# Finer head normalisation and output projection, a later route schedule, later expert-weight loads, and pad-row stores split over two queues

A Trainium2 kernel in raw Bass, reviewed for correctness before it was run.

## The reference

~~~python
import numpy as np
import jax
import jax.numpy as jnp
def _softmax(x, axis=-1):
    return jax.nn.softmax(x, axis=axis)
def _gelu(x):
    return jax.nn.gelu(x, approximate=True)
def _silu(x):
    return jax.nn.silu(x)
def _sigmoid(x):
    return jax.nn.sigmoid(x)
def _layernorm(x, axis=-1, eps=1e-05):
    m = jnp.mean(x, axis=axis, keepdims=True)
    v = jnp.var(x, axis=axis, keepdims=True)
    return (x - m) / jnp.sqrt(v + eps)
def _scatter_add(tgt, idx, src, axis=0):
    return tgt.at[idx].add(src)
def _segment_sum(src, seg, n):
    return jax.ops.segment_sum(src, seg, n)
kernel_name = 'mk_seq_preln_d1_jaxref_r8_678c91'
def setup_inputs(seed: int=0):
    np.random.seed(seed)
    _w = jnp.asarray
    def _L0_attn_setup():
        import jax, jax.numpy as jnp
        import numpy as np
        N_HEAD = 16
        PAGE_SIZE = 32
        ROPE_THETA = 10000.0
        def _rope_tables(T, D, dtype):
            inv = 1.0 / ROPE_THETA ** (np.arange(0, D, 2, dtype=np.float32) / D)
            ang = np.outer(np.arange(T, dtype=np.float32), inv)
            return (jnp.asarray(np.cos(ang), dtype), jnp.asarray(np.sin(ang), dtype))
        def _apply_rope(x, cos, sin):
            x1 = x[..., 0::2]
            x2 = x[..., 1::2]
            c = cos[None, :, None, :]
            s = sin[None, :, None, :]
            out = jnp.stack([x1 * c - x2 * s, x1 * s + x2 * c], axis=-1)
            return out.reshape(x.shape)
        key = jax.random.key(seed)
        ks = jax.random.split(key, 6)
        B, T, E = (2, 256, 128)
        L = E // 2
        sc = lambda fan: 1.0 / np.sqrt(fan)
        return {'x': jax.random.normal(ks[0], (B, T, E), jnp.float32), 'wq': jax.random.normal(ks[1], (E, E), jnp.float32) * sc(E), 'w_down': jax.random.normal(ks[2], (E, L), jnp.float32) * sc(E), 'wk_up': jax.random.normal(ks[3], (L, E), jnp.float32) * sc(L), 'wv_up': jax.random.normal(ks[4], (L, E), jnp.float32) * sc(L), 'wo': jax.random.normal(ks[5], (E, E), jnp.float32) * sc(E)}
    _L0_attn_in = _L0_attn_setup()
    def _L0_ffn_setup():
        import jax, jax.numpy as jnp
        import numpy as np
        TOP_K = 2
        NUM_EXPERTS = 8
        DIM = 128
        HIDDEN = 352
        BS, SLEN = (2, 128)
        def _grouped_ffn(x, w1, w2, w3, counts):
            num_experts = w1.shape[0]
            ends = jnp.cumsum(counts)
            starts = ends - counts
            t = jnp.arange(x.shape[0])
            out = jnp.zeros((x.shape[0], w2.shape[-1]), x.dtype)
            for e in range(num_experts):
                m = ((t >= starts[e]) & (t < ends[e])).astype(x.dtype)[:, None]
                xe = x * m
                h = jax.nn.silu(xe @ w1[e]) * (xe @ w3[e])
                out = out + h @ w2[e] * m
            return out
        key = jax.random.key(seed)
        k = jax.random.split(key, 5)
        std = 0.02
        return {'x': jax.random.normal(k[0], (BS, SLEN, DIM), jnp.float32), 'gate_w': jax.random.normal(k[1], (NUM_EXPERTS, DIM), jnp.float32) * std, 'expert_bias': jnp.zeros((NUM_EXPERTS,), jnp.float32), 'w1': jax.random.normal(k[2], (NUM_EXPERTS, DIM, HIDDEN), jnp.float32) * std, 'w2': jax.random.normal(k[3], (NUM_EXPERTS, HIDDEN, DIM), jnp.float32) * std, 'w3': jax.random.normal(k[4], (NUM_EXPERTS, DIM, HIDDEN), jnp.float32) * std}
    _L0_ffn_in = _L0_ffn_setup()
    _d = {'L0_attn_x': _L0_attn_in['x'], 'L0_attn_wq': _L0_attn_in['wq'], 'L0_attn_w_down': _L0_attn_in['w_down'], 'L0_attn_wk_up': _L0_attn_in['wk_up'], 'L0_attn_wv_up': _L0_attn_in['wv_up'], 'L0_attn_wo': _L0_attn_in['wo'], 'L0_ffn_gate_w': _L0_ffn_in['gate_w'], 'L0_ffn_expert_bias': _L0_ffn_in['expert_bias'], 'L0_ffn_w1': _L0_ffn_in['w1'], 'L0_ffn_w2': _L0_ffn_in['w2'], 'L0_ffn_w3': _L0_ffn_in['w3']}
    _x0 = _d['L0_attn_x']
    _d['L0_attn_x'] = jax.random.normal(jax.random.fold_in(jax.random.key(seed), 1), (4, 512, 128), dtype=_x0.dtype)
    del _x0
    return _d
def reference(L0_attn_x, L0_attn_wq, L0_attn_w_down, L0_attn_wk_up, L0_attn_wv_up, L0_attn_wo, L0_ffn_gate_w, L0_ffn_expert_bias, L0_ffn_w1, L0_ffn_w2, L0_ffn_w3):
    def _L0_attn_ref(x, wq, w_down, wk_up, wv_up, wo):
        import jax, jax.numpy as jnp
        import numpy as np
        N_HEAD = 16
        PAGE_SIZE = 32
        ROPE_THETA = 10000.0
        def _rope_tables(T, D, dtype):
            inv = 1.0 / ROPE_THETA ** (np.arange(0, D, 2, dtype=np.float32) / D)
            ang = np.outer(np.arange(T, dtype=np.float32), inv)
            return (jnp.asarray(np.cos(ang), dtype), jnp.asarray(np.sin(ang), dtype))
        def _apply_rope(x, cos, sin):
            x1 = x[..., 0::2]
            x2 = x[..., 1::2]
            c = cos[None, :, None, :]
            s = sin[None, :, None, :]
            out = jnp.stack([x1 * c - x2 * s, x1 * s + x2 * c], axis=-1)
            return out.reshape(x.shape)
        B, T, E = x.shape
        H = N_HEAD
        D = E // H
        q = (x @ wq).reshape(B, T, H, D)
        lat = x @ w_down
        k = (lat @ wk_up).reshape(B, T, H, D)
        v = (lat @ wv_up).reshape(B, T, H, D)
        cos, sin = _rope_tables(T, D, x.dtype)
        q = _apply_rope(q, cos, sin)
        k = _apply_rope(k, cos, sin)
        scale = 1.0 / jnp.sqrt(jnp.asarray(D, x.dtype))
        scores = jnp.einsum('bqhd,bkhd->bhqk', q, k) * scale
        pages = jnp.arange(T) // PAGE_SIZE
        allowed = pages[None, :] <= pages[:, None]
        scores = jnp.where(allowed[None, None], scores, jnp.finfo(scores.dtype).min)
        attn = jax.nn.softmax(scores, axis=-1)
        out = jnp.einsum('bhqk,bkhd->bqhd', attn, v).reshape(B, T, E)
        return out @ wo
    def _L0_ffn_ref(x, gate_w, expert_bias, w1, w2, w3):
        import jax, jax.numpy as jnp
        import numpy as np
        TOP_K = 2
        NUM_EXPERTS = 8
        DIM = 128
        HIDDEN = 352
        BS, SLEN = (2, 128)
        def _grouped_ffn(x, w1, w2, w3, counts):
            num_experts = w1.shape[0]
            ends = jnp.cumsum(counts)
            starts = ends - counts
            t = jnp.arange(x.shape[0])
            out = jnp.zeros((x.shape[0], w2.shape[-1]), x.dtype)
            for e in range(num_experts):
                m = ((t >= starts[e]) & (t < ends[e])).astype(x.dtype)[:, None]
                xe = x * m
                h = jax.nn.silu(xe @ w1[e]) * (xe @ w3[e])
                out = out + h @ w2[e] * m
            return out
        bs, slen, dim = x.shape
        num_experts = gate_w.shape[0]
        xf = x.reshape(bs * slen, dim)
        scores = jax.nn.softmax((xf @ gate_w.T).astype(jnp.float32), axis=-1)
        _, sel = jax.lax.top_k(scores + expert_bias, TOP_K)
        top_scores = jnp.take_along_axis(scores, sel, axis=1).reshape(-1)
        sel_flat = sel.reshape(-1)
        counts = jnp.zeros((num_experts,), jnp.int32).at[sel_flat].add(1)
        order = jnp.argsort(sel_flat, stable=True)
        top_scores_sorted = top_scores[order]
        token_idx = order // TOP_K
        routed = xf[token_idx] * top_scores_sorted[:, None].astype(xf.dtype)
        routed_out = _grouped_ffn(routed, w1, w2, w3, counts)
        out = jnp.zeros_like(xf).at[token_idx].add(routed_out)
        return out.reshape(bs, slen, dim)
    x = L0_attn_x
    x = x + _L0_attn_ref(_layernorm(x, axis=-1), L0_attn_wq, L0_attn_w_down, L0_attn_wk_up, L0_attn_wv_up, L0_attn_wo)
    x = x + _L0_ffn_ref(_layernorm(x, axis=-1), L0_ffn_gate_w, L0_ffn_expert_bias, L0_ffn_w1, L0_ffn_w2, L0_ffn_w3)
    return x
_drawn_inputs = setup_inputs
def setup_inputs(seed=0):
    import zlib
    import numpy as np
    out = dict(_drawn_inputs(seed))
    spreads = {'L0_ffn_expert_bias': (0.0, 0.8)}
    factors = {'L0_ffn_gate_w': 8.0, 'L0_ffn_w1': 8.0, 'L0_ffn_w2': 8.0, 'L0_ffn_w3': 8.0}
    for name, (base, spread) in spreads.items():
        noise = np.random.default_rng([zlib.crc32(name.encode()), seed]).standard_normal(out[name].shape)
        drawn = base * np.exp(spread * noise) if base else spread * noise
        out[name] = jnp.asarray(drawn.astype(out[name].dtype))
    for name, factor in factors.items():
        out[name] = (out[name] * factor).astype(out[name].dtype)
    return out
~~~

## The kernel before

This version passed the check below.

Parts that the change does not touch are left out, as marked.

~~~python
from contextlib import ExitStack
import numpy as np
import concourse.bass as bass
from concourse import mybir
F32 = mybir.dt.float32
BF16 = mybir.dt.bfloat16
U32 = mybir.dt.uint32
I32 = mybir.dt.int32
ALU = mybir.AluOpType
ACT = mybir.ActivationFunctionType
AXX = mybir.AxisListType.X
P = 128
NB, T, E = 4, 512, 128
H = 16
D = E // H
L = E // 2
PAGE = 32
NPAGE = T // PAGE
QT = T // P
NT = NB * QT
EPS = 1e-5
SCALE = 1.0 / float(np.sqrt(D))
PARTS = 3
MASK_ROW = PARTS * PARTS * D
SHIFT_ROW = MASK_ROW + NPAGE
ROWS = SHIFT_ROW + PARTS
BIG = 2.0 ** 126
SR = PARTS * H * QT // 2
HG = 4
NHG = H // HG
AUG = 32
NE, HID = 8, 352
HJ = [(0, 128), (128, 128), (256, 96)]
REGION = NB * T + P
NBLK = -(-(2 * NB * T + NE * (P - 1)) // P)
NBLK += -NBLK % 4
NQ = NBLK // 4
ROW = E + 1
NOWHERE = 1 << 20
MAX_UNITS = ([(3, h, 1) for h in range(H)] + [(2, h, 1) for h in range(H)]
             + [(1, h, 2) for h in range(0, H, 2)] + [(0, h, 4) for h in range(0, H, 4)])
NMU = len(MAX_UNITS)
NG = NHG * QT
NPAIR = 2 * NG
def constants():
# ... lines 46 to 59 left out
    return {
# ... lines 61 to 66 left out
        "c_expert": np.tile(np.stack([np.arange(NE), REGION * np.arange(NE)]).astype(np.float32), (P, 1, 1)),
# ... lines 68 to 74 left out
def build_block(nc, x, wq, w_down, wk_up, wv_up, wo, gate_w, expert_bias, w1, w2, w3, out,
                c_rope, c_krows, c_qrows, c_eye, c_eye16, c_count, c_expert, c_table, c_dest, c_pad):
    ds = bass.ds
    with ExitStack() as ctx:
        def sb(name, shape, dt=F32):
            return ctx.enter_context(nc.sbuf_tensor(name, shape, dt))
        def ps(name, shape, dt=F32):
            return ctx.enter_context(nc.psum_tensor(name, shape, dt))
        def sem(name):
            return ctx.enter_context(nc.semaphore(name))
        parts_dram = nc.dram_tensor("parts_dram", (NB, 2, PARTS, P, T), BF16, kind="Internal").ap()
        shift_dram = nc.dram_tensor("shift_dram", (NB, PARTS * H * QT, P), BF16, kind="Internal").ap()
        heads_dram = nc.dram_tensor("heads_dram", (NB, NHG * P, T), F32, kind="Internal").ap()
        rows_dram = nc.dram_tensor("rows_dram", ((NE + 1) * REGION, ROW), F32, kind="Internal").ap()
        y_dram = nc.dram_tensor("y_dram", (2 * NB * T, E), F32, kind="Internal").ap()
# ... lines 90 to 153 left out
        SEQ = H * T // 2
# ... lines 155 to 168 left out
        GRANT, GRANT_DMA = 1, 16
# ... lines 170 to 199 left out
        best_found, go_next = sem("best_found"), sem("go_next")
        table_step, table_ready = sem("table_step"), sem("table_ready")
        blk_loaded = [sem(f"blk_loaded{k}") for k in range(4)]
        where_done, blkT_ps, blkT_copied = sem("where_done"), sem("blkT_ps"), sem("blkT_copied")
# ... lines 204 to 212 left out
        def tiles(b):
            return slice(QT * b, QT * (b + 1))
        @block.sync
        def _(sp):
# ... lines 217 to 230 left out
            def stack_parts(b, w):
# ... lines 232 to 234 left out
                part = parts_dram[b, w].rearrange("k (d h) t -> k d (h t)", d=D)
                loaded = stack0_loaded if isinstance(b, int) and b == 0 else stack_loaded
                for k in range(PARTS):
                    r0 = PARTS * D * k
                    if w == 0:
                        sp.dma_start(q_stack[r0:r0 + PARTS * D, b, :],
                                     part[k:k + 1].to_broadcast([PARTS, D, H * T])).then_inc(loaded, 16)
                    else:
                        sp.dma_start(k_stack[r0:r0 + PARTS * D, b, :],
                                     part.rearrange("k d n -> (k d) n")).then_inc(loaded, 16)
# ... lines 245 to 252 left out
            def save_heads(b, hg):
                sp.wait_ge(heads_copied, b * NHG + hg + 1 + GRANT)
                sp.dma_start(heads_dram[b, hg * P:(hg + 1) * P, :], heads_sb[:, hg % 2, :]).then_inc(heads_saved[hg % 2], 16)
            def load_sums(b):
                for s in range(2):
                    sp.wait_ge(heads_saved[s], b * 32 + 32 + GRANT_DMA)
                head = heads_dram[b].rearrange("(h r) t -> h r t", r=AUG)
                sp.dma_start(numer[:, ds(b * T, T)], head[:, 0:D, :]).then_inc(sums_loaded, 16)
                sp.dma_start(denom[:, ds(b * T, T)], head[:, D:2 * D, :]).then_inc(sums_loaded, 16)
                sp.wait_ge(sums_loaded, b * 32 + 32)
            load_shift(0)
            sp.dma_start(rows_dram[NE * REGION:NE * REGION + P, :], c_pad).then_inc(pad_saved, 16)
            with sp.Fori(1, NB - 1) as b:
                for hg in range(2):
                    save_heads(b - 1, hg)
                    stack_parts(b + 1, hg)
                load_shift(b)
                save_heads(b - 1, 2)
                save_heads(b - 1, 3)
                load_sums(b - 1)
                sp.sem_inc(go_load, 1)
            sp.wait_ge(pv_done, 2 * NG + GRANT)
            for w, src in enumerate((w1, w3)):
                sp.dma_start(w13[w], src.rearrange("e k n -> k e n")).then_inc(experts_loaded, 16)
            for j, (j0, nj) in enumerate(HJ):
                sp.dma_start(w2_sb[0:nj, :, j, :], w2[:, j0:j0 + nj, :].rearrange("e k n -> k e n")).then_inc(experts_loaded, 16)
            for hg in range(2):
                save_heads(NB - 2, hg)
            load_shift(NB - 1)
            for hg in range(2, NHG):
                save_heads(NB - 2, hg)
            load_sums(NB - 2)
            for hg in range(NHG):
                save_heads(NB - 1, hg)
            load_sums(NB - 1)
            sp.wait_ge(table_ready, 1)
            for e in range(NE):
                row = sp.value_load(free_row[0:1, e:e + 1], min_val=e * REGION, max_val=(e + 1) * REGION - P)
                sp.dma_start(rows_dram[ds(row, P), :], c_pad).then_inc(pad_saved, 16)
            def load_block(n, k):
                row = sp.value_load(first_rows[0:1, ds(n, 1)], min_val=0, max_val=NE * REGION)
                sp.dma_start(blk[:, k, :], rows_dram[ds(row, P), :]).then_inc(blk_loaded[k], 16)
            sp.wait_ge(table_ready, 2)
            sp.wait_ge(rows_sent, 16 * 2 * NT)
            sp.wait_ge(pad_saved, 16 * (NE + 1))
            for n in range(4):
                load_block(n, n)
            with sp.Fori(1, NBLK // 4) as p:
                for k in range(4):
                    sp.wait_ge(blkT_ps, p * 4 + k - 3)
                    sp.wait_ge(where_done, p * 4 + k - 3)
                    sp.sem_inc(go_load, 1)
                    load_block(p * 4 + k, k)
            for k in range(4):
                sp.wait_ge(y_sent[k], 16 * (NBLK // 4))
            y_tok = y_dram.rearrange("(k t p) e -> k p t e", k=2, p=P)
            for b in range(NB):
                for k in range(2):
# ... lines 311 to 316 left out
        def _(pool):
# ... lines 318 to 358 left out
            def fill_values(b):
                pool.wait_ge(v_copied, b + 1)
                pool.wait_ge(pv_done, b * NG + GRANT)
                pool.wait_ge(aug_filled, 2)
                nc.gpsimd.tensor_copy(v_aug[:, :, :, 0:D],
# ... lines 364 to 404 left out
        def _(act):
            act.sem_inc(exp_done, GRANT)
            act.sem_inc(heads_copied, GRANT)
            for dst, src in ((w_raw[0:L, 1], wk_up), (w_raw[0:L, 2], wv_up), (w_raw[:, 0], wq), (w_raw[:, 3], wo)):
                act.dma_start(dst, src).then_inc(w_loaded, 16)
            for dst, src in ((eye[:], c_eye), (rope[:].rearrange("p k t -> p (k t)"), c_rope)):
                act.dma_start(dst, src).then_inc(c_loaded, 16)
            for dst, src in ((eye16[:], c_eye16), (gw_sb[:], gate_w), (bias_sb[:], expert_bias.unsqueeze(0).to_broadcast([P, NE])),
                             (count[:], c_count), (expert[:], c_expert), (table_in[:], c_table), (dest[:], c_dest)):
                act.dma_start(dst, src).then_inc(r_loaded, 16)
            def copy_xT(b, bank):
                act.wait_ge(xT_ps, b + 1)
                if not isinstance(b, int) or b:
                    act.wait_ge(v_ps, b)
                nc.scalar.copy(xT[:], bank).then_inc(xT_copied, 1)
            def round_part0(b, w):
                act.wait_ge(sum_done, b * 2 + w + 1)
                if not isinstance(b, int) or b:
                    act.wait_ge(parts_saved[w], b * 16)
                nc.scalar.copy(parts[:, w, 0], rotated).then_inc(part0_done, 1)
            def round_part1(b, w):
                act.wait_ge(rest_done, b * 2 + w + 1)
                nc.scalar.copy(parts[:, w, 1], rest).then_inc(part1_done, 1)
            def copy_v(b):
                act.wait_ge(v_ps, b + 1)
                nc.scalar.copy(v_all[:, ds(b * QT, QT), :].rearrange("p t e -> p (t e)"), ps_m[:]).then_inc(v_copied, 1)
            for b in range(2):
                copy_xT(b, ps_o[:])
# ... lines 433 to 437 left out
            def copy_heads(b, hg):
                act.wait_ge(pv_done, b * NG + QT * (hg + 1) + GRANT)
                act.wait_ge(heads_saved[hg % 2], b * 32 + 16 * (hg // 2) + GRANT_DMA)
                nc.scalar.copy(heads_sb[:, hg % 2, :], ps_o[:]).then_inc(heads_copied, 1)
            def exponentials(b, g):
                n = T - P * (g % QT)
                act.wait_ge(pv_done, b * NG + max(g - 1, 0) + GRANT)
                for j in range(2):
                    act.wait_ge(scores_ready, b * NPAIR + 2 * g + j + 1)
                    nc.scalar.activation(prob[:, g % 2, 2 * j:2 * j + 2, 0:n], ps_b2[:, j, :, 0:n], ACT.Exp,
                                         scale=SCALE).then_inc(exp_done, 1)
                if g % QT == 0 and g > 0:
                    copy_heads(b, g // QT - 1)
            def copy_xn2T(b):
                act.wait_ge(xn2T_ps, b + 1)
                if b:
                    act.wait_ge(logits_done, b)
                nc.scalar.copy(xn2T, ps_m[:]).then_inc(xn2T_copied, 1)
            def exp_gate(b):
                act.wait_ge(gate_in, b + 1)
                nc.scalar.activation(route[:, 2], route[:, 1], ACT.Exp).then_inc(gate_exp, 1)
            with act.Fori(1, NB - 1) as b:
                for g in range(NG):
                    exponentials(b - 1, g)
                    if g == 0:
# ... lines 463 to 466 left out
                        if g == PART1_AT[w]:
                            round_part1(b + 1, w)
                    if g == COPY_V_AT:
                        copy_v(b + 1)
                copy_heads(b - 1, NHG - 1)
            for b, routes in ((NB - 2, ROUTE_AT[0:1]), (NB - 1, ROUTE_AT[1:])):
                for g in range(NG):
                    exponentials(b, g)
                    for r, at in routes:
                        if g == at["turn"]:
                            copy_xn2T(r)
                        if g == at["gate"]:
                            exp_gate(r)
                copy_heads(b, NHG - 1)
            for r, at in ROUTE_AT[1:]:
                if at["turn"] >= NG:
                    copy_xn2T(r)
                if at["gate"] >= NG:
                    exp_gate(r)
            copy_xn2T(NB - 1)
            exp_gate(NB - 1)
            def copy_blkT(n, k):
                act.wait_ge(blkT_ps, n + 1)
                if not (isinstance(n, int) and n < 2):
                    act.wait_ge(up_done, n - 1)
                nc.scalar.copy(blkT[:, k % 2, :], ps_o[:, 0:P]).then_inc(blkT_copied, 1)
            def silu(n, k):
                act.wait_ge(up_done, n + 1)
                if not (isinstance(n, int) and n < 2):
                    act.wait_ge(hid_done, n - 1)
                nc.scalar.activation(gate[:, k % 2, :], ps_b[:, 2 * (k % 2), 0:HID], ACT.Silu).then_inc(gate_done, 1)
            def copy_hidT(n, k):
                act.wait_ge(hidT_ps, n + 1)
                if not (isinstance(n, int) and n < 2):
                    act.wait_ge(down_done, n - 1)
                nj = HJ[2][1]
                nc.scalar.copy(hidT[:, k % 2, 0:2 * P], ps_a[:, k % 2, 0:2 * P]).then_inc(hidT_copied, 1)
                nc.scalar.copy(hidT[0:nj, k % 2, 2 * P:3 * P], ps_a[0:nj, k % 2, 2 * P:3 * P]).then_inc(hidT_copied, 1)
            def step(n, k, last=NBLK):
                late = not isinstance(n, int)
                if late or n + 1 < last:
                    copy_blkT(n + 1, k + 1)
                if late or n < last:
# ... lines 510 to 513 left out
            for n in range(4):
                step(n, n)
            with act.Fori(1, NBLK // 4 - 1) as p:
                for k in range(4):
                    step(p * 4 + k, k)
# ... lines 519 to 521 left out
        def _(dve):
            dve.sem_inc(shift_step, GRANT)
            def norm_stats(b):
                dve.wait_ge(x_loaded[b], 16)
                if b:
                    dve.wait_ge(moments_done, NT // NB * b)
                for j in range(QT):
                    nc.vector.bn_stats(stats[:, j, :], x_sb[:, b * QT + j, :]).then_inc(stats_done, 1)
# ... lines 530 to 534 left out
                nc.vector.tensor_scalar(veps[:, tiles(b)], moments[:, tiles(b), 1], EPS, None, ALU.add).then_inc(var_done, 1)
            def permuted(i, src):
                v = src.rearrange("p (h i two) -> p i two h", i=D // 2, two=2)
                own = w_proj[:, i].rearrange("p (i two h) -> p i two h", i=D // 2, two=2)
                swapped = w_proj[:, i + 1].rearrange("p (i two h) -> p i two h", i=D // 2, two=2)
# ... lines 540 to 572 left out
            def split_maxima(b):
                done = b * 4 + GRANT
                dve.wait_ge(max_read, b * NMU + NMU)
                if not isinstance(b, int) or b:
                    dve.wait_ge(shiftT_done, b)
                nc.vector.tensor_copy(shift[:, 0], negmax[:]).then_inc(shift_step, 1)
                dve.wait_ge(shift_step, done + 1)
                nc.vector.tensor_tensor(shift_rest[:], negmax[:], shift[:, 0], ALU.subtract).then_inc(shift_step, 1)
                dve.wait_ge(shift_step, done + 2)
                nc.vector.tensor_copy(shift[:, 1], shift_rest[:]).then_inc(shift_step, 1)
                dve.wait_ge(shift_step, done + 3)
                nc.vector.tensor_tensor(shift[:, 2], shift_rest[:], shift[:, 1], ALU.subtract).then_inc(shift_step, 1)
            def copy_shiftT(b):
                dve.wait_ge(shiftT_done, b + 1)
# ... lines 587 to 602 left out
            copy_shiftT(0)
            dve.wait_ge(shift_step, 4 + GRANT)
            for n in range(AHEAD):
                maximum(1, n)
            with dve.Fori(1, NB - 1) as b:
                for what, n in pass_order(PREPARE):
# ... lines 609 to 611 left out
                        maximum(b + 1, n)
                    elif what == "rotate":
                        rotate(b + 1, n, ps_m[:])
                    elif what == "split":
                        split_maxima(b)
                        dve.wait_ge(shift_step, b * 4 + 4 + GRANT)
                    elif what == "shift":
                        copy_shiftT(b)
            dve.wait_ge(r_loaded, 16 * 7)
            per = lambda a: a.rearrange("p (t e) -> p t e", e=NE)
            over = lambda a: a.to_broadcast([P, QT, NE])
            R = [per(route[:, k]) for k in range(12)]
            largest, total, inverse = R[0][:, :, 0:1], R[0][:, :, 1:2], R[0][:, :, 2:3]
            logits = per(ps_m[:, 0:QT * NE])
            rank = per(ps_m[:, QT * NE:2 * QT * NE])
            added = ps_m[:, 2 * QT * NE:2 * QT * NE + NE]
            n_step = [0]
            def routed(instruction):
                n_step[0] += 1
                instruction.then_inc(route_step, 1)
                dve.wait_ge(route_step, n_step[0])
            def normalise_heads(b):
                cols = slice(b * T, (b + 1) * T)
                dve.wait_ge(sums_loaded, b * 32 + 32)
                nc.vector.reciprocal(denom[:, cols], denom[:, cols]).then_inc(inv_done, 1)
                dve.wait_ge(inv_done, b + 1)
                nc.vector.tensor_tensor(numer[:, cols], numer[:, cols], denom[:, cols], ALU.mult).then_inc(normed, 1)
            def add_residual(b):
                xb = x_sb[:, tiles(b), :].rearrange("p t e -> p (t e)")
                dve.wait_ge(wo_done, b + 1)
                nc.vector.tensor_tensor(xb, ps_m[:], xb, ALU.add).then_inc(x2_ready, 1)
                dve.wait_ge(x2_ready, b + 1)
                for j in range(QT):
                    nc.vector.bn_stats(stats[:, j, :], x_sb[:, b * QT + j, :]).then_inc(stats2, 1)
                dve.wait_ge(stats2, b * QT + QT)
                for j in range(QT):
                    nc.vector.bn_aggr(moments[:, j, :], stats[:, j, :]).then_inc(moments2, 1)
                dve.wait_ge(moments2, b * QT + QT)
                nc.vector.tensor_scalar(veps[:, 0:QT], moments[:, 0:QT, 1], EPS, None, ALU.add).then_inc(var2, 1)
            def second_norm(b):
                dve.wait_ge(rstd2, b + 1)
                for j in range(QT):
                    nc.vector.tensor_scalar(xn2[:, j], x_sb[:, b * QT + j, :], moments[:, j, 0:1], rstd[:, j:j + 1],
                                            ALU.subtract, ALU.mult).then_inc(xn2_ready, 1)
            def gate_input(b):
                dve.wait_ge(logits_done, b + 1)
                routed(nc.vector.tensor_reduce(largest, logits, AXX, ALU.max))
                nc.vector.tensor_tensor(R[1], logits, over(largest), ALU.subtract).then_inc(gate_in, 1)
            def choose(b):
                dve.wait_ge(gate_exp, b + 1)
                routed(nc.vector.tensor_reduce(total, R[2], AXX, ALU.add))
# ... lines 663 to 676 left out
                for k in range(2):
                    routed(nc.vector.tensor_tensor(R[10], R[8 + k], R[3], ALU.mult))
                    routed(nc.vector.tensor_reduce(picked[:, 0, k], R[10], AXX, ALU.add))
            def find_places(b):
                if b:
                    dve.wait_ge(rows_sent, 16 * 2 * QT * b)
                else:
                    for w in range(2):
                        dve.wait_ge(parts_saved[w], 16 * NB)
# ... lines 686 to 691 left out
                    routed(nc.vector.tensor_reduce(picked[:, 1, k], R[10], AXX, ALU.add))
                nc.vector.tensor_copy(place[:], picked[:, 1]).then_inc(place_ready, 1)
                for j in range(QT):
                    for k in range(2):
                        nc.vector.tensor_scalar(rows[:, k, j, 0:E], xn2[:, j], picked[:, 0, k, j:j + 1], None,
                                                ALU.mult).then_inc(rows_ready, 1)
                assert n_step[0] == ROUTE_STEPS * (b + 1), n_step[0]
            route_stages = {"heads": normalise_heads, "residual": add_residual, "norm": second_norm,
                            "gate": gate_input, "choose": choose, "places": find_places}
            for what, n in pass_order(ROUTE_FIRST):
                if what == "max":
                    maximum(NB - 1, n)
                elif what == "split":
                    split_maxima(NB - 1)
                elif what == "shift":
                    copy_shiftT(NB - 1)
                elif what in route_stages:
                    route_stages[what](n)
            for what, n in pass_order(ROUTE_REST, maxima=False):
                if what in route_stages:
                    route_stages[what](n)
            for stage in (normalise_heads, add_residual, second_norm, gate_input, choose, find_places):
                stage(NB - 1)
            n_table = [0]
            def tabled(instruction):
                n_table[0] += 1
                instruction.then_inc(table_step, 1)
                dve.wait_ge(table_step, n_table[0])
            n0 = NBLK * NE
            block_no = table_in[:, 0:n0].rearrange("p (n e) -> p n e", e=NE)
            up_to = table_in[:, n0:n0 + NE * NE].rearrange("p (e f) -> p e f", e=NE)
            first_row = table_in[:, n0 + NE * NE:n0 + NE * NE + NE]
            n1 = n0 + NE * NE + NE
            block_no1 = table_in[:, n1:n1 + NBLK]
            place_value = table_in[:, n1 + NBLK:].rearrange("p (k n) -> p k n", k=2)
            wide = [tables[:, k].rearrange("p (n e) -> p n e", e=NE) for k in range(2)]
            S = [short[:, k] for k in range(8)]
            e1 = lambda k: S[k][:, 0:NE]
            nc.vector.tensor_copy(free_row[:], expert[0:1, 1]).then_inc(table_ready, 1)
            tabled(nc.vector.tensor_tensor(e1(0), expert[0:1, 1], first_row, ALU.subtract))
            tabled(nc.vector.tensor_scalar(e1(1).bitcast(I32), e1(0), float(P - 1), None, ALU.add))
            tabled(nc.vector.tensor_scalar(e1(2).bitcast(I32), e1(1).bitcast(I32), P.bit_length() - 1, None, ALU.logical_shift_right))
            tabled(nc.vector.tensor_copy(e1(3), e1(2).bitcast(I32)))
# ... lines 735 to 743 left out
            tabled(nc.vector.tensor_tensor(S[1], S[7], S[0], ALU.mult))
            tabled(nc.vector.tensor_scalar(S[2], S[5], float(REGION), None, ALU.mult))
            nc.vector.tensor_tensor(first_rows[:], S[1], S[2], ALU.add).then_inc(table_ready, 1)
            tabled(nc.vector.tensor_scalar(S[3], S[5], float(NE - 1), None, ALU.min))
            for k in range(2):
                tabled(nc.vector.tensor_tensor(S[4 + k], S[3], place_value[:, k], ALU.mult))
            for k in range(2):
                tabled(nc.vector.tensor_reduce(S[6 + k][:, 0:NQ], S[4 + k].rearrange("p (g n) -> p g n", n=4), AXX, ALU.add))
            nc.vector.tensor_copy(experts[:, 0:1], S[6][:, 0:1]).then_inc(table_ready, 1)
            nc.vector.tensor_tensor(experts[:, 1:NQ], S[6][:, 1:NQ], S[7][:, 0:NQ - 1], ALU.add).then_inc(table_ready, 1)
            def keep_where(p, k):
                dve.wait_ge(blk_loaded[k], p * 16 + 16)
# ... lines 756 to 787 left out
        def _(pe):
# ... lines 789 to 834 left out
            def transpose_shift(b):
                pe.wait_ge(shift_step, b * 4 + 4 + GRANT)
                if isinstance(b, int) and b == NB - 1:
                    pe.wait_ge(route_step, ROUTE_STEPS)
                else:
                    pe.wait_ge(v_copied, b + 2)
                for k in range(2):
                    last = nc.tensor.transpose(shiftT_ps[:, k, :], shift_cols[:, k * SR:(k + 1) * SR], eye16[:])
                last.then_inc(shiftT_done, 1)
            def scores(b, g, j):
# ... lines 845 to 847 left out
                u = 2 * g + j
                pe.wait_ge(exp_done, b * NPAIR + max(u - 1, 0) + GRANT)
                for a in range(2):
                    h = HG * hg + 2 * j + a
# ... lines 852 to 854 left out
            def values(b, g):
                hg, kt = divmod(g, QT)
                pe.wait_ge(exp_done, b * NPAIR + 2 * g + 2 + GRANT)
                if g == 0:
                    pe.wait_ge(v_aug_ready, b + 1)
                if kt == 0:
                    pe.wait_ge(heads_copied, b * NHG + hg + GRANT)
                for a in range(HG):
                    last = nc.tensor.matmul(ps_o[a * AUG:(a + 1) * AUG, kt * P:T], v_aug[:, kt, HG * hg + a, :],
                                            prob[:, g % 2, a, 0:T - kt * P], start=kt == 0, stop=kt == QT - 1)
                last.then_inc(pv_done, 1)
            for b in range(2):
                turn_x(b, ps_o)
# ... lines 868 to 883 left out
            with pe.Fori(1, NB - 1) as b:
                for what, n in pass_order(PREPARE):
                    if what == "max":
                        max_unit(b, n)
                    elif what == "next max":
                        if n == 0:
                            pe.wait_ge(stack_loaded, b * STACK_DMAS + STACK_DMAS)
                        max_unit(b + 1, n)
                    elif what == "scores":
                        scores(b - 1, n // 2, n % 2)
                    elif what == "values":
                        values(b - 1, n)
                    elif what == "x":
                        turn_x(b + 1, ps_m)
                    elif what == "project":
                        project(b + 1, n, ps_m[:])
                    elif what == "v":
                        project_v(b + 1)
                    elif what == "shift":
                        transpose_shift(b)
            def out_project(b):
                pe.wait_ge(normed, b + 1)
                if b:
                    pe.wait_ge(route_step, b * ROUTE_STEPS)
                pe.wait_ge(shiftT_copied, NB if b else NB - 1)
                for j in range(QT):
                    last = nc.tensor.matmul(ps_m[:, j * P:(j + 1) * P], numer[:, (b * QT + j) * P:(b * QT + j + 1) * P],
                                            w_raw[:, 3], start=True, stop=True)
                last.then_inc(wo_done, 1)
            def turn_xn2(b):
                pe.wait_ge(xn2_ready, QT * (b + 1))
                for j in range(QT):
                    last = nc.tensor.transpose(ps_m[:, j * P:(j + 1) * P], xn2[:, j, :], eye[:])
                last.then_inc(xn2T_ps, 1)
            def gate_logits(b):
                pe.wait_ge(xn2T_copied, b + 1)
                for j in range(QT):
                    last = nc.tensor.matmul(ps_m[:, j * NE:(j + 1) * NE], xn2T[:, j * P:(j + 1) * P], gwT[:], start=True, stop=True)
                last.then_inc(logits_done, 1)
            def ranks(b):
                pe.wait_ge(taken_ready, b + 1)
                r0, n = QT * NE, QT * NE
                for i in range(QT):
                    here = ps_m[:, r0 + i * NE:r0 + (i + 1) * NE]
                    nc.tensor.matmul(here, count[:, 0], taken[:, i * NE:(i + 1) * NE], start=True, stop=(i == 0))
                    for j in range(i):
                        nc.tensor.matmul(here, count[:, 1], taken[:, j * NE:(j + 1) * NE], start=False, stop=(j == i - 1))
                for j in range(QT):
# ... lines 932 to 934 left out
            route_stages = {"out": out_project, "turn": turn_xn2, "logits": gate_logits, "ranks": ranks}
            for what, n in pass_order(ROUTE_FIRST):
                if what == "max":
                    max_unit(NB - 1, n)
                elif what == "scores":
                    scores(NB - 2, n // 2, n % 2)
                elif what == "values":
                    values(NB - 2, n)
                elif what == "shift":
                    transpose_shift(NB - 1)
                elif what in route_stages:
                    route_stages[what](n)
            for what, n in pass_order(ROUTE_REST, maxima=False):
                if what == "scores":
                    scores(NB - 1, n // 2, n % 2)
                elif what == "values":
                    values(NB - 1, n)
                elif what in route_stages:
                    route_stages[what](n)
            for stage in (out_project, turn_xn2, gate_logits, ranks):
                stage(NB - 1)
            def turn_blk(n, k):
                if isinstance(n, int) and n < 4:
                    pe.wait_ge(blk_loaded[k % 4], 16)
                elif isinstance(n, int):
                    pe.wait_ge(blk_loaded[k % 4], 16 * (n // 4 + 1))
                else:
                    pe.wait_ge(blk_loaded[k % 4], n * 4 - (k % 4) * 4 + 16)
                if not (isinstance(n, int) and n == 0):
                    pe.wait_ge(blkT_copied, n)
                nc.tensor.transpose(ps_o[:, 0:P], blk[:, k % 4, 0:E], eye[:]).then_inc(blkT_ps, 1)
            def experts_of(p):
                packed = pe.value_load(experts[0:1, ds(p, 1)], min_val=0, max_val=NE ** 6 - 1)
                return [(packed >> 3 * i) & (NE - 1) for i in range(6)]
            def up(n, k, e):
                pe.wait_ge(blkT_copied, n + 1)
# ... lines 971 to 973 left out
                for w in range(2):
                    last = nc.tensor.matmul(ps_b[:, 2 * (k % 2) + w, 0:HID], blkT[:, k % 2, :], w13[w][:, ds(e, 1), :],
                                            start=True, stop=True)
                last.then_inc(up_done, 1)
            def turn_hid(n, k):
                pe.wait_ge(hid_done, n + 1)
                if not (isinstance(n, int) and n < 2):
                    pe.wait_ge(hidT_copied, n * 2 - 2)
                for j, (j0, nj) in enumerate(HJ):
                    last = nc.tensor.transpose(ps_a[0:nj, k % 2, j * P:(j + 1) * P], hid[:, k % 2, j0:j0 + nj], eye[:])
                last.then_inc(hidT_ps, 1)
            def down(n, k, e):
                pe.wait_ge(hidT_copied, n * 2 + 2)
                if not (isinstance(n, int) and n == 0):
                    pe.wait_ge(y_ready, n)
                for j, (j0, nj) in enumerate(HJ):
                    last = nc.tensor.matmul(ps_m[:, 0:E], hidT[0:nj, k % 2, j * P:(j + 1) * P], w2_sb[0:nj, ds(e, 1), j, :],
                                            start=(j == 0), stop=(j == 2))
                last.then_inc(down_done, 1)
            def step(n, k, e, last=NBLK):
# ... lines 994 to 1000 left out
                if late or n >= 2:
                    down(n - 2, k + 2, e[k])
            pe.wait_ge(experts_loaded, 16 * 5)
            pe.wait_ge(table_ready, 4)
            turn_blk(0, 0)
            e = experts_of(0)
            for n in range(4):
                step(n, n, e)
            with pe.Fori(1, NQ - 1) as p:
                e = experts_of(p)
                for k in range(4):
                    step(p * 4 + k, k, e)
            e = experts_of(NQ - 1)
            for k in range(6):
                step(NBLK - 4 + k, k, e)
AHEAD = 8
MAX_PER_STEP = (4, 3, 2, 2)
assert NHG * sum(MAX_PER_STEP) == NMU
SHIFT_AT = 13
PREPARE = [("x", 0, 0)] + [(what, i, i + 1) for i in range(4) for what in ("project", "rotate")] + [("v", 0, 5), ("shift", 0, SHIFT_AT)]
PART0_AT, PART1_AT, COPY_V_AT = (3, 5), (4, 6), 7
def route_at(b, heads, out, residual, norm, turn, logits, gate, choose, ranks, places):
    return b, dict(heads=heads, out=out, residual=residual, norm=norm, turn=turn, logits=logits, gate=gate,
                   choose=choose, ranks=ranks, places=places)
ROUTE_AT = [route_at(0, 0, 2, 2, 3, 4, 5, 6, 7, 9, 10),
            route_at(1, 0, 2, 2, 3, 4, 5, 5, 6, 8, 8),
            route_at(2, 8, 10, 10, 11, 12, 13, 13, 14, 16, 16)]
ROUTE_FIRST = [(what, b, at) for b, stages in ROUTE_AT[0:1] for what, at in stages.items()] + [("shift", 0, SHIFT_AT)]
ROUTE_REST = [(what, b, at) for b, stages in ROUTE_AT[1:] for what, at in stages.items()]
def pass_order(stages, maxima=True):
    order, unit = [], AHEAD
    def maximum():
        nonlocal unit
        order.append(("max", unit) if unit < NMU else ("next max", unit - NMU))
        unit += 1
        if unit == NMU:
            order.append(("split", 0))
    for g in range(NG):
        left = MAX_PER_STEP[g % QT] if maxima else 0
        if left:
            maximum()
        order += [(what, which) for what, which, at in stages if at == g]
        for j in range(2):
            order.append(("scores", 2 * g + j))
            if left > 1 + j:
                maximum()
        if g:
            order.append(("values", g - 1))
        if left > 3:
            maximum()
    order.append(("values", NG - 1))
    return order + [(what, which) for what, which, at in stages if at >= NG]
ROUTE_STEPS = 5 + 1 + 2 + 4 + 1 + 2 + 4
STACK_DMAS = 16 * 2 * PARTS
_INS = ["L0_attn_x", "L0_attn_wq", "L0_attn_w_down", "L0_attn_wk_up", "L0_attn_wv_up", "L0_attn_wo",
        "L0_ffn_gate_w", "L0_ffn_expert_bias", "L0_ffn_w1", "L0_ffn_w2", "L0_ffn_w3"]
def kernel(**inputs):
# ... lines 1058 to 1061 left out
    for name in _INS:
        a = np.ascontiguousarray(inputs[name])
        arrays[name] = a
        args.append(nc.dram_tensor(name, a.shape, mybir.dt.from_np(a.dtype), kind="ExternalInput").ap())
    out = nc.dram_tensor("out", (NB, T, E), F32, kind="ExternalOutput").ap()
    consts = {}
    for name, a in constants().items():
        arrays[name] = a
        consts[name] = nc.dram_tensor(name, a.shape, mybir.dt.from_np(a.dtype), kind="ExternalInput").ap()
    build_block(nc, *args, out, **consts)
    r = run_bass_kernel_spmd(nc, [arrays], core_ids=[0])
    return r.results[0]["out"]
~~~

## The change

The change shortens the stretches where engines wait on each other around the second half of the block. Head normalisation now runs per 128-token tile, so the output projection can start on a tile as soon as that tile is ready, and the route stages are re-timed around the attention steps. On the sync queue the expert weights load after the head sums of batch 2, so those sums no longer queue behind large transfers. The eight pad-row stores that follow the table's first step are shared between the sync and scalar queues.

~~~diff
--- before.py
+++ after.py
@@ -270,24 +270,24 @@
                 save_heads(b - 1, 2)
                 save_heads(b - 1, 3)
                 load_sums(b - 1)
                 sp.sem_inc(go_load, 1)
-            sp.wait_ge(pv_done, 2 * NG + GRANT)
-            for w, src in enumerate((w1, w3)):
-                sp.dma_start(w13[w], src.rearrange("e k n -> k e n")).then_inc(experts_loaded, 16)
-            for j, (j0, nj) in enumerate(HJ):
-                sp.dma_start(w2_sb[0:nj, :, j, :], w2[:, j0:j0 + nj, :].rearrange("e k n -> k e n")).then_inc(experts_loaded, 16)
             for hg in range(2):
                 save_heads(NB - 2, hg)
             load_shift(NB - 1)
             for hg in range(2, NHG):
                 save_heads(NB - 2, hg)
             load_sums(NB - 2)
+            sp.wait_ge(pv_done, 2 * NG + GRANT)
+            for w, src in enumerate((w1, w3)):
+                sp.dma_start(w13[w], src.rearrange("e k n -> k e n")).then_inc(experts_loaded, 16)
+            for j, (j0, nj) in enumerate(HJ):
+                sp.dma_start(w2_sb[0:nj, :, j, :], w2[:, j0:j0 + nj, :].rearrange("e k n -> k e n")).then_inc(experts_loaded, 16)
             for hg in range(NHG):
                 save_heads(NB - 1, hg)
             load_sums(NB - 1)
             sp.wait_ge(table_ready, 1)
-            for e in range(NE):
+            for e in range(0, NE, 2):
                 row = sp.value_load(free_row[0:1, e:e + 1], min_val=e * REGION, max_val=(e + 1) * REGION - P)
                 sp.dma_start(rows_dram[ds(row, P), :], c_pad).then_inc(pad_saved, 16)
             def load_block(n, k):
                 row = sp.value_load(first_rows[0:1, ds(n, 1)], min_val=0, max_val=NE * REGION)
@@ -484,8 +484,12 @@
                 if at["gate"] >= NG:
                     exp_gate(r)
             copy_xn2T(NB - 1)
             exp_gate(NB - 1)
+            act.wait_ge(table_ready, 1)
+            for e in range(1, NE, 2):
+                row = act.value_load(free_row[0:1, e:e + 1], min_val=e * REGION, max_val=(e + 1) * REGION - P)
+                act.dma_start(rows_dram[ds(row, P), :], c_pad).then_inc(pad_saved, 16)
             def copy_blkT(n, k):
                 act.wait_ge(blkT_ps, n + 1)
                 if not (isinstance(n, int) and n < 2):
                     act.wait_ge(up_done, n - 1)
@@ -629,13 +633,13 @@
             def routed(instruction):
                 n_step[0] += 1
                 instruction.then_inc(route_step, 1)
                 dve.wait_ge(route_step, n_step[0])
-            def normalise_heads(b):
-                cols = slice(b * T, (b + 1) * T)
-                dve.wait_ge(sums_loaded, b * 32 + 32)
+            def normalise_heads(t):
+                cols = slice(t * P, (t + 1) * P)
+                dve.wait_ge(sums_loaded, 32 * (t // QT + 1))
                 nc.vector.reciprocal(denom[:, cols], denom[:, cols]).then_inc(inv_done, 1)
-                dve.wait_ge(inv_done, b + 1)
+                dve.wait_ge(inv_done, t + 1)
                 nc.vector.tensor_tensor(numer[:, cols], numer[:, cols], denom[:, cols], ALU.mult).then_inc(normed, 1)
             def add_residual(b):
                 xb = x_sb[:, tiles(b), :].rearrange("p t e -> p (t e)")
                 dve.wait_ge(wo_done, b + 1)
@@ -709,9 +713,11 @@
                     route_stages[what](n)
             for what, n in pass_order(ROUTE_REST, maxima=False):
                 if what in route_stages:
                     route_stages[what](n)
-            for stage in (normalise_heads, add_residual, second_norm, gate_input, choose, find_places):
+            for t in range((NB - 1) * QT, NT):
+                normalise_heads(t)
+            for stage in (add_residual, second_norm, gate_input, choose, find_places):
                 stage(NB - 1)
             n_table = [0]
             def tabled(instruction):
                 n_table[0] += 1
@@ -901,13 +907,13 @@
                         project_v(b + 1)
                     elif what == "shift":
                         transpose_shift(b)
             def out_project(b):
-                pe.wait_ge(normed, b + 1)
                 if b:
                     pe.wait_ge(route_step, b * ROUTE_STEPS)
                 pe.wait_ge(shiftT_copied, NB if b else NB - 1)
                 for j in range(QT):
+                    pe.wait_ge(normed, b * QT + j + 1)
                     last = nc.tensor.matmul(ps_m[:, j * P:(j + 1) * P], numer[:, (b * QT + j) * P:(b * QT + j + 1) * P],
                                             w_raw[:, 3], start=True, stop=True)
                 last.then_inc(wo_done, 1)
             def turn_xn2(b):
@@ -1021,13 +1027,16 @@
 PART0_AT, PART1_AT, COPY_V_AT = (3, 5), (4, 6), 7
 def route_at(b, heads, out, residual, norm, turn, logits, gate, choose, ranks, places):
     return b, dict(heads=heads, out=out, residual=residual, norm=norm, turn=turn, logits=logits, gate=gate,
                    choose=choose, ranks=ranks, places=places)
-ROUTE_AT = [route_at(0, 0, 2, 2, 3, 4, 5, 6, 7, 9, 10),
-            route_at(1, 0, 2, 2, 3, 4, 5, 5, 6, 8, 8),
-            route_at(2, 8, 10, 10, 11, 12, 13, 13, 14, 16, 16)]
-ROUTE_FIRST = [(what, b, at) for b, stages in ROUTE_AT[0:1] for what, at in stages.items()] + [("shift", 0, SHIFT_AT)]
-ROUTE_REST = [(what, b, at) for b, stages in ROUTE_AT[1:] for what, at in stages.items()]
+ROUTE_AT = [route_at(0, (0, 1, 2, 3), 4, 4, 5, 6, 7, 8, 9, 11, 12),
+            route_at(1, (0, 0, 0, 0), 1, 1, 2, 4, 5, 5, 6, 8, 8),
+            route_at(2, (9, 9, 9, 9), 10, 10, 11, 13, 14, 14, 15, 16, 16)]
+def route_stages_of(routes):
+    return [entry for b, stages in routes for what, at in stages.items()
+            for entry in ([(what, QT * b + j, at[j]) for j in range(QT)] if what == "heads" else [(what, b, at)])]
+ROUTE_FIRST = route_stages_of(ROUTE_AT[0:1]) + [("shift", 0, SHIFT_AT)]
+ROUTE_REST = route_stages_of(ROUTE_AT[1:])
 def pass_order(stages, maxima=True):
     order, unit = [], AHEAD
     def maximum():
         nonlocal unit
~~~

## The check

The check is the build for the chip, then a run in the instruction-level simulator with its race detector on. The run must end, and the outputs must be finite and agree with the reference within bounds. The ways it can end:

A. it passes
B. a data race: two accesses to the same memory (SBUF, PSUM or DRAM) that nothing orders, a PSUM bank conflict among them
C. a semaphore race: a wait that different increments can meet, or an increment or clear that is not ordered with a wait and can change what the wait sees
D. deadlock or hang: instructions wait on each other for ever, whether the build finds the cycle, the simulator stops, or the run times out
E. NaN or inf turns up in an output or on the way
F. wrong values: finite, but they differ from the reference by more than the check allows
G. a read of memory that was never written or still holds another tile's data, or an access out of bounds
H. the build refuses the kernel: no space, an operand or instruction that the hardware rules do not allow, or a check of the builder such as low-precision accumulation
I. the chip stops the program with an error

## The review, before the run

**`pad_saved`, now fed from two queues.** SP issues one early pad, then `range(0, NE, 2)` gives 4. ACT's `range(1, NE, 2)` gives 4. That is 9 DMAs and 144, which is `16 * (NE + 1)`. The only wait shown is SP's, and it asks for the full total. No subset of completions can meet it, and nothing increments afterwards. Each store covers P rows inside `[e*REGION, (e+1)*REGION)`, so the two queues' writes are disjoint. Their relation to the pool's row stores is what it was on SP alone.

**`free_row` on ACT.** DVE writes it once with `.then_inc(table_ready, 1)`, and ACT reads it after `act.wait_ge(table_ready, 1)`. ACT parks there after `exp_gate(NB - 1)`. DVE needs nothing more from ACT before `table_ready`, since `choose(3)` only needs `gate_exp` 4. ACT's next work, `copy_blkT`, follows `load_block`, which needs these pads anyway. There is no cycle. SP and PE already use `value_load`, and SP already uses a `ds(row, P)` DMA.

**`inv_done` and `normed`.** `route_stages_of` emits t = 0..3, then 4..7, then 8..11, and the tail runs 12..15. The order is ascending, so `inv_done >= t + 1` names the right reciprocal. `normed` ends at 16. PE waits `b * QT + j + 1` before the matmul that reads columns `(b*QT+j)*P`, which are the columns tile t wrote.

**`sums_loaded`.** `32 * (t // QT + 1)` gives 32, 64, 96 and 128. SP waits each pair out before loading the next, so a threshold cannot be met by a later batch.

**`ps_m`.** All four `out_project` matmuls still follow the `route_step` and `shiftT_copied` waits. Between tiles DVE touches only SBUF for this route. `add_residual` waits `wo_done`, incremented by the last matmul. Each matmul is its own `start=True, stop=True` group on separate columns, so the pause between tiles loses no partial sum.

**Schedule, first pass.** Route 0 runs out 4, norm 5, turn 6, logits 7, gate 8, choose 9, ranks 11, places 12. The shift transpose at 13 needs `route_step` 19, and places at 12 supplies it. The split needs 36 maxima: 33 fall in g = 0..11 and the third at g = 12 completes them, before 13. PE logits at 7 waits for ACT's copy after `exponentials(2, 6)`, whose scores PE issued at g = 6. DVE's choose at 9 waits for ACT's gate at 8, which needs PE work only up to g = 8.

**Schedule, second pass.** Route 1 out at 1 needs DVE's heads at 0 and `shiftT_copied` 4 from the previous pass. Route 2 heads at 9 follow places(1) at 8, so `route_step` 38 is reached before PE's out at 10. Its turn is at 13, and logits and gate are at 14. PE issues logits before scores 28, and ACT gates after `exponentials(3, 14)`. Choose at 15 and ranks at 16 follow. ACT takes `turn` and `gate` from the same table, so the engines agree.

**SP reorder.** The weights keep their `pv_done` 2*NG wait and now start later, so overwriting an older buffer is no riskier. `experts_loaded` still totals 80. `save_heads(2, ...)` and `load_shift(3)` keep their own waits. `copy_heads(3, 0)` needs `heads_saved[0]` 112, reached by `save_heads(2, 2)`. `load_sums(2)` depends only on the previous pass's heads, so DVE at g = 9 cannot be stuck behind it.

**Shapes and numerics.** The per-tile slices tile the old 512-column slice exactly. The arithmetic is elementwise and unchanged, and no new uninitialised read appears. The stage list yields integer `at` values, as `pass_order` expects.

**Least trusted place.** It is the two-queue `pad_saved`. The Trainium skill's DMA page warns that DMAs in flight on one semaphore make partial counts meaningless. Here only the full count is used. An unshown wait on a smaller `pad_saved` count, or an unshown pool wait tied to the old batch-level `normed`, would be the remaining way to fail.

Chances: A 84%, B 4%, C 5%, D 3%, E 0.5%, F 1%, G 1%, H 1%, I 0.5%.

Forecast: A.

## The result

The version passed the check.

## Which parts matter

Each of these was run through the same check:

- the change without its part at lines 274 to 278 (from `sp.wait_ge(pv_done, 2 * NG + GRANT)`) of the kernel before: passed the check
- the change without its part at lines 285 to 289 (from `for hg in range(NHG):`) of the kernel before: failed with a data race ("RaceCondition: Single-core race (core 0) / WRITE(rows_dram) without proper synchronization with prior op WRITE(rows_dram) that updates pad_saved to 32, but this WRITE only waited on pad_saved >= 16. Both are SDMA packets (numbered per (queue, engine) ring, over the whole run, in the order their producers registered them): prior is packets on HWDGE queue of Activation (qActDynamicHW) engines 0,1,2,3,4,5,6,7,8,9,10,11,12,13,14,15 (#13 on engine 0); current is packets on HWDGE queue of SP (qSPDynamicHW) engines 0,1,2,3,4,5,6,7,8,9,10,11,12,13,14,15 (#79 on ")
- the change without its part at lines 633 to 713 (from `def normalise_heads(b):`) of the kernel before: was refused by the build ("IndexError: slice (Some(2048), Some(2560), None) for dimension 1 is out of range [0, 2048] for [128, 2048] /   line 1078, in kernel: build_block(nc, *args, out, **consts) /   line 525, in build_block: @block.vector")

## Why

**Pad rows on two queues.** This place decides most, and a left-out run bears on it. SP keeps `for e in range(0, NE, 2)` and ACT gets `for e in range(1, NE, 2)`. Both wait for `table_ready` 1, and nothing orders one queue's stores against the other's. They are safe because they write different rows: each `value_load` bounds `row` to `e * REGION` up to `(e + 1) * REGION - P`, and a store covers P rows, so it stays in its own expert's region.

Leaving out the part at lines 285 to 289 puts SP back to `range(NE)` while ACT still stores the odd experts, so the odd pads are written twice. The detector reported exactly that kind of pair: a write to `rows_dram` from the Activation queue against one from the SP queue. The full change also leaves the two queues unordered and passes, which fits a detector that compares bytes rather than whole tensors.

That variant also has no expert-weight load at all, since the early copy is deleted and the late one is in the missing part. PE's `experts_loaded` wait of 80 could then never be met. The race came first, so this was not seen.

**The `pad_saved` total.** One early store, four on SP and four on ACT give 9 × 16 = 144, which is the `16 * (NE + 1)` that SP waits for before the first `load_block`. The race message also speaks of a wait on `pad_saved >= 16`. No printed line holds such a wait. It may stand in the lines left out, or the 16 may be what the detector counts as already ordered before the write by other waits; which of the two cannot be read here.

**Tile numbering.** `route_stages_of` turns each batch into `QT * b + j`. Leaving out the part at lines 633 to 713 restores 512-column slices under these numbers. Tiles 0 to 3 still fit, and tile 4 asks for columns 2048 to 2560 of 2048, which is the refusal printed. With the new slice of P columns, tile 15 ends at 2048.

PE must count the same way, and `pe.wait_ge(normed, b * QT + j + 1)` does. Had PE kept `normed >= b + 1`, that wait would have let its batch-0 matmuls read tiles 1 to 3 after only tile 0 was normalised, unless waits in the lines left out prevent it (not run).

**The route schedule.** In the first pass DVE does `places` for batch 0 at g = 12 and `copy_shiftT` at g = 13. PE's `transpose_shift(NB - 1)` at g = 13 waits for `route_step` 19, which `places` completes. With `places` at 14, DVE would stand at `copy_shiftT` first, waiting for a PE transpose that itself waits for the later `places`: a deadlock (not run). In the second pass `places` for batch 1 is at 8, before PE's `out` for batch 2 at 10, so `route_step` 38 is reached.

**The expert weights.** `load_sums(2)` follows `heads_copied` 13, which ACT makes only after `pv_done` 49. The moved wait for 33 is therefore already met at its new place. Leaving out only the deletion at lines 274 to 278 loads the weights twice and passed. The early load is thus tolerated beside the late one, and removing it is not what makes the version pass.

**Not settled.** No run isolates the PE wait, the new `ROUTE_AT` numbers or the ACT stores alone. No timing is shown, so whether the change is faster is open.

## On a chip

The pass leaves open how the SP and ACT pad stores interleave on real queues. The Trainium skill's "DMA: Bandwidth & Descriptors" says nothing orders DMAs across the 16 engines and that only a full semaphore count means the data landed; the code answers with disjoint rows and a wait for all 144, but the count of 16 named by the tool cannot be tied to a printed wait. No chip run is shown.

## The review in hindsight

The forecast was right. The deciding step was to treat the two queues as unordered and rest on bytes: "Each store covers P rows inside `[e*REGION, (e+1)*REGION)`, so the two queues' writes are disjoint." The run with SP's loop put back to all experts shows this was the load-bearing fact, because storing the odd pads from both queues was reported as a race.

The tile count 0 to 15 against `normed` 16 was also sound, and the refusal at column 2048 agrees with the ascending order it gave.

The review ranked "An unshown wait on a smaller `pad_saved` count" among its remaining ways to fail. The tool text of the left-out run names a count of 16 as what the SP write had waited for; whether that is an explicit wait in the lines left out cannot be read here, and the full version passed. The review could have gone further on the moved weight load, where the `pv_done` wait can be shown already met (33 against 49). No real error is found in it.

## What to carry to other kernels

When a loop of stores is split between two DMA queues, check that the two index sets share no element and that the bytes of different indices cannot overlap, because without a semaphore wait nothing orders the queues. Then add the increments of both and compare them with every wait on that semaphore. When a stage goes from batches to tiles, change its slice, its counters and its callers together: here the old slice under the new numbers was refused by the build.
